# A change to a kernel

A Trainium2 kernel in Tile for eight cores. Each change is traced through the code before it is run; then its result is given, and at the end why.

## The inputs

From the reference program:

~~~python
kernel_name = 'mk_adj_ffn_d1_adj_r2_12a894'
_drawn_inputs = setup_float32
def setup_float32(seed: int=0):
    np.random.seed(seed)
    _w = jnp.asarray
    def _rec_inputs():
        import jax
        import jax.numpy as jnp
        _gk = jax.random.key(0)
        x = -0.0005207 + 1.001 * jax.random.normal(jax.random.fold_in(_gk, 1), (4096, 128), jnp.float32)
        _a = jax.random.bernoulli(jax.random.fold_in(_gk, 2), 0.00195312, (4096, 4096))
        _af = _a.astype(jnp.float32)
        adj = _af
        return (x, adj)
    x, adj = _rec_inputs()
    def _L0_gnn_setup():
        import jax, jax.numpy as jnp
        import numpy as np
        N, M, D = (4096, 4096, 128)
        GAMMA = 0.1
        NEG = -9000000000000000.0
        XAVIER_GAIN = 1.414
        key = jax.random.key(0)
        k1, k2, k3, k4, k5 = jax.random.split(key, 5)
        input1 = jax.random.normal(k1, (N, D), dtype=jnp.float32)
        input2 = jax.random.normal(k2, (M, D), dtype=jnp.float32)
        adj = (jax.random.uniform(k3, (N, M)) < 0.004).astype(jnp.float32)
        std = XAVIER_GAIN * float(np.sqrt(2.0 / (D + 1)))
        a1 = jax.random.normal(k4, (D, 1), dtype=jnp.float32) * std
        a2 = jax.random.normal(k5, (D, 1), dtype=jnp.float32) * std
        return {'input1': input1, 'input2': input2, 'adj': adj, 'a1': a1, 'a2': a2}
    _L0_gnn_all = _L0_gnn_setup()
    _L0_gnn_in = {k: v for k, v in _L0_gnn_all.items() if k in ('input2', 'a1', 'a2')}
    del _L0_gnn_all
    def _L0_ffn_setup():
        import jax, jax.numpy as jnp
        import numpy as np
        IN_CH = 128
        OUT_CH = 128
        key = jax.random.key(0)
        kx, kw, kb = jax.random.split(key, 3)
        x = jax.random.normal(kx, (8, 2048, IN_CH), dtype=jnp.float32)
        bound = 1.0 / np.sqrt(IN_CH)
        weight = jax.random.uniform(kw, (OUT_CH, IN_CH), dtype=jnp.float32, minval=-bound, maxval=bound)
        bias = jax.random.uniform(kb, (OUT_CH,), dtype=jnp.float32, minval=-bound, maxval=bound)
        return {'x': x, 'weight': weight, 'bias': bias}
    _L0_ffn_all = _L0_ffn_setup()
    _L0_ffn_in = {k: v for k, v in _L0_ffn_all.items() if k in ('weight', 'bias')}
    del _L0_ffn_all
    return {'x': x, 'adj': adj, 'L0_gnn_input2': _L0_gnn_in['input2'], 'L0_gnn_a1': _L0_gnn_in['a1'], 'L0_gnn_a2': _L0_gnn_in['a2'], 'L0_ffn_weight': _L0_ffn_in['weight'], 'L0_ffn_bias': _L0_ffn_in['bias']}
def setup_float32(seed=0):
    import zlib
    import numpy as np
    out = dict(_drawn_inputs(seed))
    spreads = {}
    factors = {'L0_ffn_bias': 3.466}
    for name, (base, spread) in spreads.items():
        noise = np.random.default_rng([zlib.crc32(name.encode()), seed]).standard_normal(out[name].shape)
        drawn = base * np.exp(spread * noise) if base else spread * noise
        out[name] = jnp.asarray(drawn.astype(out[name].dtype))
    for name, factor in factors.items():
        out[name] = (out[name] * factor).astype(out[name].dtype)
    return out
def setup_inputs():
    return {k: jnp.asarray(v).astype(jnp.bfloat16) for k, v in setup_float32(0).items()}
~~~

## The kernel

This version passes the check below.

~~~python
import math
import concourse.bass as bass
import concourse.tile as tile
from concourse import mybir
from concourse.masks import make_identity
BF = mybir.dt.bfloat16
F32 = mybir.dt.float32
I32 = mybir.dt.int32
ALU = mybir.AluOpType
ACT = mybir.ActivationFunctionType
AX = mybir.AxisListType
ET = mybir.EngineType
PSUM = bass.MemoryType.PSUM
N_IT = 4
N_JT = 32
LOG_SCALE = 72.0 * math.log(2.0)
LN_EPS = 1e-5
T_LIMIT = 20.0
RHO_LIMIT = 2.0 ** 25
NEG_BIG = -3.0e38
N_J1 = 24
POOL_U = range(25, 32)
HALVES = ((0, 0), (0, 1), (0, 2), (0, 3), (1, 0), (1, 1), (1, 2), (2, 0), (2, 1), (2, 2), (3, 0), (3, 1), (3, 2))
def input_shard_spec():
    return {
        "x": (("core_a", "core_b", "hbm"), None),
        "adj": (("core_a", "core_b", "hbm"), None),
    }
def kernel(tc, ins, outs):
    nc = tc.nc
    x, adj, vin = ins["x"], ins["adj"], ins["L0_gnn_input2"]
    a1, a2, wf, bias = ins["L0_gnn_a1"], ins["L0_gnn_a2"], ins["L0_ffn_weight"], ins["L0_ffn_bias"]
    out = outs[0]
    with (
        tc.tile_pool(name="const", bufs=1) as cp,
        tc.tile_pool(name="big", bufs=1) as bp,
        tc.tile_pool(name="work", bufs=2) as wp,
        tc.tile_pool(name="dram", bufs=1, space=bass.MemoryType.DRAM) as dp,
        tc.tile_pool(name="tp", bufs=3, space=PSUM) as tpp,
        tc.tile_pool(name="acc", bufs=1, space=PSUM) as accp,
        tc.tile_pool(name="misc", bufs=1, space=PSUM) as mp,
        tc.manual_schedule(engines={ET.PE, ET.DVE, ET.Activation, ET.SP, ET.Pool}),
    ):
        nc.scalar.preload_act_table_set("natural_log_exp_and_others")
        xs = cp.tile([128, N_IT, 128], BF, name="xs")
        nc.sync.dma_start(out=xs[:], in_=x[:, :].rearrange("(t p) d -> p t d", p=128))
        a1s = cp.tile([128, 1], BF, name="a1s")
        a2s = cp.tile([128, 1], BF, name="a2s")
        nc.scalar.dma_start(out=a1s[:], in_=a1[:, :])
        nc.scalar.dma_start(out=a2s[:], in_=a2[:, :])
        ws = cp.tile([128, 128], BF, name="ws")
        nc.scalar.dma_start(out=ws[:], in_=wf[:, :])
        bs = cp.tile([1, 128], BF, name="bs")
        vr = [bp.tile([128, 8, 128], BF, name=f"vr{g}") for g in range(4)]
        ar = {(it, g): bp.tile([128, 1024], BF, name=f"ar{it}_{g}") for it, g in HALVES}
        a2h = bp.tile([128, 12, 256], BF, name="a2h")
        def load_v(g):
            nc.sync.dma_start(out=vr[g][:], in_=vin[g * 1024:(g + 1) * 1024, :].rearrange("(p b) d -> p b d", b=8))
        def load_a(it, g):
            nc.sync.dma_start(out=ar[it, g][:], in_=adj[it * 128:(it + 1) * 128, g * 1024:(g + 1) * 1024])
        def load_a2():
            src = adj[128:512, 3072:4096].rearrange("(c p) (r f) -> r p c f", p=32, r=4)
            for r in range(4):
                nc.sync.dma_start(out=a2h[r * 32:(r + 1) * 32], in_=src[r])
        load_v(0)
        load_a(0, 0)
        load_v(1)
        load_v(2)
        load_v(3)
        for it, g in HALVES[1:10]:
            load_a(it, g)
        load_a2()
        for it, g in HALVES[10:]:
            load_a(it, g)
        nc.sync.dma_start(out=bs[:], in_=bias[:].rearrange("(a d) -> a d", a=1))
        warm = cp.tile([128, 128], BF, name="warm")
        nc.vector.memset(warm[:], 1.0)
        ones = cp.tile([128, 512], BF, name="ones")
        nc.vector.memset(ones[:], 1.0)
        nls = cp.tile([128, 1], F32, name="nls")
        nc.vector.memset(nls[:], -LOG_SCALE)
        epsc = cp.tile([128, 1], F32, name="epsc")
        nc.vector.memset(epsc[:], LN_EPS)
        tiny = cp.tile([128, 1], F32, name="tiny")
        nc.vector.memset(tiny[:], 1e-30)
        ident = cp.tile([128, 128], BF, name="ident")
        make_identity(nc, ident[:])
        identf = cp.tile([128, 128], F32, name="identf")
        make_identity(nc, identf[:])
        va = []
        for g in range(4):
            vg = bp.tile([128, 8, 130], BF, name=f"va{g}")
            nc.gpsimd.memset(vg[:, :, 128:130], 1.0)
            va.append(vg)
        wm = accp.tile([128, 512], F32, name="wm", tag="acc2")
        for _ in range(28):
            nc.tensor.matmul(wm[:, 0:128], lhsT=warm[:], rhs=warm[:], start=True, stop=True)
        ea = cp.tile([128, N_JT], F32, name="ea")
        eb = cp.tile([128, N_JT], F32, name="eb")
        t_all = cp.tile([128, N_JT], F32, name="t_all")
        tps = mp.tile([128, N_JT], F32, name="tps", tag="m")
        vq = [vr[g][:] for g in range(4)]
        tvs, vTs = {}, {}
        def v_trans(g):
            tvs[g] = tpp.tile([128, 1024], BF, name="tv", tag="tp")
            for b in range(8):
                nc.tensor.transpose(tvs[g][:, b * 128:(b + 1) * 128], vq[g][:, b, :], ident[:])
        def v_evac(g, on_act):
            vTs[g] = wp.tile([128, 1024], BF, name="vT")
            if on_act:
                nc.scalar.activation(vTs[g][:], tvs[g][:], ACT.Copy)
            else:
                nc.vector.tensor_copy(out=vTs[g][:], in_=tvs[g][:])
        def v_dot(g):
            for b in range(8):
                jt = g * 8 + b
                nc.tensor.matmul(tps[:, jt:jt + 1], lhsT=vTs[g][:, b * 128:(b + 1) * 128], rhs=a2s[:],
                                 start=(jt == 0), stop=(b == 7), skip_group_check=True)
        def v_exp(h):
            hs = slice(h * 16, (h + 1) * 16)
            nc.scalar.activation(ea[:, hs], tps[:, hs], ACT.Exp, bias=nls[:])
            nc.scalar.activation(eb[:, hs], tps[:, hs], ACT.Exp, bias=nls[:], scale=0.2)
        def v_aug(g):
            nc.gpsimd.tensor_copy(out=va[g][:, :, 0:128], in_=vq[g])
        aT = [bp.tile([128, N_J1 if it else N_JT, 128], BF, name=f"aT{it}") for it in range(N_IT)]
        aTx = bp.tile([128, N_JT - N_J1, 384], BF, name="aTx")
        tpa, accs = {}, {}
        def a_trans(k):
            src = ar[HALVES[k]][:].rearrange("p (k b) -> p b k", b=8)
            tpa[k] = tpp.tile([128, 1024], BF, name="tpa", tag="tp")
            for b in range(8):
                nc.tensor.transpose(tpa[k][:, b * 128:(b + 1) * 128], src[:, b, :], ident[:])
        def a_evac(k):
            it, g = HALVES[k]
            nc.scalar.activation(aT[it][:, g * 8:(g + 1) * 8, :].rearrange("p a b -> p (a b)"), tpa[k][:], ACT.Copy)
        def a_trans2():
            for b in range(8):
                nc.vector.transpose(out=aTx[:, b, :], in_=a2h[:, :, b::8])
        def product(it, jts, lhs, reg, first, last):
            if it not in accs:
                accs[it] = accp.tile([128, 512], F32, name=f"acc{it}", tag=f"acc{it}")
            for jt in jts:
                nc.tensor.matmul(accs[it][:, reg * 256:reg * 256 + 129], lhsT=lhs(jt),
                                 rhs=va[jt // 8][:, jt % 8, 0:129],
                                 start=(first and jt == 0), stop=(last and jt == N_JT - 1), skip_group_check=True)
        def agg(k):
            it, g = HALVES[k]
            product(it, range(g * 8, g * 8 + 8), lambda jt: aT[it][:, jt, :], 0, True, True)
        def agg2(it):
            product(it, range(N_J1, N_JT), lambda jt: aTx[:, jt - N_J1, it * 128 - 128:it * 128], 0, True, True)
        a1r = cp.tile([128, 128], BF, name="a1r")
        a1f = cp.tile([128, 1], F32, name="a1f")
        st = cp.tile([128, N_IT, 6], F32, name="st")
        mv = cp.tile([128, N_IT, 2], F32, name="mv")
        rs = cp.tile([128, N_IT], F32, name="rs")
        xn = cp.tile([128, N_IT, 128], BF, name="xn")
        xT = cp.tile([128, 512], BF, name="xT")
        rho = cp.tile([128, 512], BF, name="rho")
        chk = cp.tile([128, 2], F32, name="chk")
        s_bc = cp.tile([128, 512], F32, name="s_bc")
        xmb = cp.tile([128, N_IT, 128], F32, name="xmb")
        x0 = cp.tile([128, N_IT, 128], F32, name="x0")
        us = (bp.tile([128, N_J1, 512], BF, name="u1"), bp.tile([128, N_JT - N_J1, 512], BF, name="u2"))
        def u(jt):
            return us[jt // N_J1][:, jt % N_J1, :]
        def upper(jts):
            for jt in jts:
                eng = nc.gpsimd if jt in POOL_U else nc.vector
                eng.tensor_scalar(out=u(jt), in0=rho[:], scalar1=ea[:, jt:jt + 1], scalar2=eb[:, jt:jt + 1],
                                  op0=ALU.mult, op1=ALU.max)
        for t in range(N_IT):
            nc.vector.bn_stats(out=st[:, t, :], in_=xs[:, t, :])
        for t in range(N_IT):
            nc.vector.bn_aggr(out=mv[:, t, :], in_=st[:, t, :])
        nc.scalar.activation(rs[:], mv[:, :, 1], ACT.Ln, bias=epsc[:])
        nc.scalar.activation(rs[:], rs[:], ACT.Exp, scale=-0.5)
        wst = cp.tile([128, 1], F32, name="wst")
        wc = cp.tile([128, 128], BF, name="wc")
        nc.scalar.activation(wc[:], ws[:], ACT.Copy, scale=1.0 / 128.0, accum_out=wst[:])
        nc.gpsimd.tensor_scalar(out=wc[:], in0=ws[:], scalar1=wst[:], scalar2=None, op0=ALU.subtract)
        nc.vector.tensor_copy(out=a1f[:], in_=a1s[:])
        nc.vector.tensor_scalar(out=a1r[:], in0=ones[:, 0:128], scalar1=a1f[:], scalar2=None, op0=ALU.mult)
        v_trans(0)
        v_evac(0, False)
        a_trans(0)
        a_evac(0)
        v_trans(1)
        v_dot(0)
        for g in range(4):
            v_aug(g)
        for it in range(N_IT):
            nc.gpsimd.tensor_scalar(out=x0[:, it, :], in0=xs[:, it, :], scalar1=mv[:, it, 0:1], scalar2=None,
                                    op0=ALU.subtract)
        for t in range(N_IT):
            nc.vector.tensor_scalar(out=xn[:, t, :], in0=xs[:, t, :], scalar1=mv[:, t, 0:1], scalar2=rs[:, t:t + 1],
                                    op0=ALU.subtract, op1=ALU.mult)
        tx = tpp.tile([128, 1024], BF, name="tx", tag="tp")
        for t in range(N_IT):
            nc.tensor.transpose(tx[:, t * 128:(t + 1) * 128], xn[:, t, :], ident[:])
        nc.vector.tensor_copy(out=xT[:], in_=tx[:, 0:512])
        v_evac(1, False)
        v_trans(2)
        sp = accp.tile([128, 512], F32, name="sp", tag="acc3")
        nc.tensor.matmul(sp[:], lhsT=a1r[:], rhs=xT[:], start=True, stop=True)
        nc.scalar.activation(rho[:], sp[:], ACT.Exp, scale=0.8, accum_out=chk[:, 0:1])
        agg(0)
        v_dot(1)
        v_exp(0)
        v_evac(2, False)
        a_trans(1)
        a_evac(1)
        v_trans(3)
        v_dot(2)
        upper(range(0, 2))
        v_evac(3, False)
        a_trans(2)
        a_evac(2)
        v_dot(3)
        v_exp(1)
        nc.scalar.activation(t_all[:], tps[:], ACT.Copy)
        agg(1)
        upper(POOL_U)
        upper(range(2, 12))
        okc = cp.tile([128, 2], BF, name="okc")
        flag = cp.tile([1, 1], I32, name="flag")
        nc.vector.tensor_reduce(out=chk[:, 1:2], in_=t_all[:], axis=AX.X, op=ALU.max, apply_absolute_value=True)
        nc.vector.tensor_scalar(out=okc[:, 0:1], in0=chk[:, 1:2], scalar1=T_LIMIT, scalar2=None, op0=ALU.is_le)
        nc.vector.scalar_tensor_tensor(out=okc[:, 1:2], in0=chk[:, 0:1], scalar=RHO_LIMIT, in1=okc[:, 0:1],
                                       op0=ALU.is_le, op1=ALU.mult)
        upper(range(12, POOL_U[0]))
        wT = cp.tile([128, 128], BF, name="wT")
        bb = cp.tile([128, 128], F32, name="bb")
        misc = None
        n_h = len(HALVES)
        for k in range(3, n_h):
            a_trans(k)
            agg(k - 1)
            a_evac(k)
            if k == 6:
                nc.scalar.activation(s_bc[:], sp[:], ACT.Copy)
                misc = mp.tile([128, 512], F32, name="misc", tag="m")
                nc.tensor.matmul(misc[0:1, 0:1], lhsT=okc[:, 1:2], rhs=ones[:, 0:1], start=True, stop=False,
                                 skip_group_check=True)
                nc.tensor.matmul(misc[:, 128:256], lhsT=ones[0:1, 0:128], rhs=bs[:], start=False, stop=True,
                                 skip_group_check=True)
                nc.scalar.activation(bb[:], misc[:, 128:256], ACT.Copy)
                tw = tpp.tile([128, 1024], BF, name="tw", tag="tp")
                nc.tensor.transpose(tw[:, 0:128], wc[:], ident[:])
                nc.scalar.activation(wT[:], tw[:, 0:128], ACT.Copy)
                nc.vector.tensor_scalar(out=flag[:], in0=misc[0:1, 0:1], scalar1=127.5, scalar2=None, op0=ALU.is_lt)
        agg(n_h - 1)
        unsafe = nc.values_load(flag[0:1, 0:1], engines=[ET.DVE, ET.SP, ET.Activation], min_val=0, max_val=1)
        with tc.If(unsafe > 0):
            t_dram = dp.tile([4096], F32, name="t_dram")
            m_dram = dp.tile([512], F32, name="m_dram")
            with tc.tile_pool(name="slow", bufs=1) as fp:
                nc.sync.dma_start(out=t_dram[:].rearrange("(g p b) -> p g b", p=128, b=8),
                                  in_=t_all[:].rearrange("p (g b) -> p g b", b=8))
                t_bc = fp.tile([128, 1024], F32, name="t_bc")
                rows = fp.tile([128, 1024], BF, name="rows")
                pen = fp.tile([128, 1024], F32, name="pen")
                mt = fp.tile([128, N_IT, 4], F32, name="mt")
                for g in range(4):
                    gs = slice(g * 1024, (g + 1) * 1024)
                    nc.sync.dma_start(out=t_bc[:], in_=t_dram[gs].rearrange("(a n) -> a n", a=1).broadcast_to([128, 1024]))
                    for it in range(N_IT):
                        nc.sync.dma_start(out=rows[:], in_=adj[it * 128:(it + 1) * 128, gs])
                        nc.vector.tensor_scalar(out=pen[:], in0=rows[:], scalar1=0.0, scalar2=NEG_BIG,
                                                op0=ALU.is_le, op1=ALU.mult)
                        nc.vector.tensor_tensor(out=pen[:], in0=pen[:], in1=t_bc[:], op=ALU.add)
                        nc.vector.tensor_reduce(out=mt[:, it, g:g + 1], in_=pen[:], axis=AX.X, op=ALU.max)
                mt2 = fp.tile([128, N_IT], F32, name="mt2")
                nc.vector.tensor_reduce(out=mt2[:], in_=mt[:], axis=AX.X, op=ALU.max)
                nc.sync.dma_start(out=m_dram[:].rearrange("(t p) -> p t", p=128), in_=mt2[:])
                m = fp.tile([128, 512], F32, name="m")
                nc.sync.dma_start(out=m[:], in_=m_dram[:].rearrange("(a n) -> a n", a=1).broadcast_to([128, 512]))
                nc.vector.tensor_tensor(out=m[:], in0=m[:], in1=s_bc[:], op=ALU.add)
                nc.vector.scalar_tensor_tensor(out=m[:], in0=m[:], scalar=0.2, in1=m[:], op0=ALU.mult, op1=ALU.max)
                for jt in range(N_JT):
                    z = fp.tile([128, 512], F32, name="z")
                    nc.vector.tensor_scalar(out=z[:], in0=s_bc[:], scalar1=t_all[:, jt:jt + 1], scalar2=None, op0=ALU.add)
                    nc.vector.scalar_tensor_tensor(out=z[:], in0=z[:], scalar=0.2, in1=z[:], op0=ALU.mult, op1=ALU.max)
                    nc.vector.tensor_tensor(out=z[:], in0=z[:], in1=m[:], op=ALU.subtract)
                    nc.vector.tensor_scalar(out=z[:], in0=z[:], scalar1=0.0, scalar2=-200.0, op0=ALU.min, op1=ALU.max)
                    nc.scalar.activation(u(jt), z[:], ACT.Exp, bias=nls[:])
        ys, qs = {}, {}
        def epi_y(it):
            qs[it] = wp.tile([128, 2], F32, name="q", bufs=4)
            ys[it] = wp.tile([128, 128], F32, name="y", bufs=4)
            nc.scalar.activation(ys[it][:], accs[it][:, 0:128], ACT.Copy, scale=0.9)
            nc.scalar.activation(qs[it][:, 0:1], accs[it][:, 128:129], ACT.Ln, scale=0.1, bias=tiny[:])
            nc.scalar.activation(qs[it][:, 0:1], qs[it][:, 0:1], ACT.Exp, scale=-1.0)
            nc.gpsimd.tensor_tensor(out=ys[it][:], in0=ys[it][:], in1=x0[:, it, :], op=ALU.add)
        mine = bp.tile([128, N_IT, 128], BF, name="mine")
        every = bp.tile([128, N_IT, 1024], BF, name="every")
        w = [bp.tile([128, N_JT, 128], BF, name=f"w{it}") for it in range(N_IT)]
        def weights(it):
            nc.vector.tensor_tensor(out=w[it][:, 0:N_J1, :], in0=aT[it][:, 0:N_J1, :],
                                    in1=us[0][:, :, it * 128:(it + 1) * 128], op=ALU.min)
        def weights2(it):
            a = aT[0][:, N_J1:, :] if it == 0 else aTx[:, :, it * 128 - 128:it * 128]
            nc.vector.tensor_tensor(out=w[it][:, N_J1:, :], in0=a, in1=us[1][:, :, it * 128:(it + 1) * 128], op=ALU.min)
        def att(it, jts):
            product(it, jts, lambda jt: w[it][:, jt, :], 1, False, True)
        J1, J2 = range(N_J1), range(N_J1, N_JT)
        zs, fs, rss, svs, zTs = {}, {}, {}, {}, {}
        incs = []
        def epi_z(it):
            num, den = accs[it][:, 256:384], accs[it][:, 384:385]
            q = qs[it]
            nc.vector.tensor_scalar(out=q[:, 1:2], in0=den, scalar1=2.0 ** -110, scalar2=q[:, 0:1],
                                    op0=ALU.max, op1=ALU.mult)
            nc.vector.reciprocal(out=q[:, 1:2], in_=q[:, 1:2])
            z = zs[it] = wp.tile([128, 128], F32, name="z")
            nc.vector.scalar_tensor_tensor(out=z[:], in0=num, scalar=q[:, 1:2], in1=ys[it][:], op0=ALU.mult, op1=ALU.add)
            sv = svs[it] = wp.tile([128, 8], F32, name="sv")
            nc.vector.bn_stats(out=sv[:, 0:6], in_=z[:])
            nc.vector.bn_aggr(out=sv[:, 6:8], in_=sv[:, 0:6])
            nc.gpsimd.tensor_tensor(out=xmb[:, it, :], in0=z[:], in1=xmb[:, it, :], op=ALU.add)
        def epi_t(it):
            t = tpp.tile([128, 512], F32, name="zT", tag="tp")
            nc.tensor.transpose(t[:, 0:128], zs[it][:], identf[:])
            zT = zTs[it] = wp.tile([128, 128], BF, name="zTs")
            nc.scalar.activation(zT[:], t[:, 0:128], ACT.Copy)
            r = rss[it] = wp.tile([128, 1], F32, name="rr")
            nc.scalar.activation(r[:], svs[it][:, 7:8], ACT.Ln, bias=epsc[:])
            nc.scalar.activation(r[:], r[:], ACT.Exp, scale=-0.5)
        def epi_f(it):
            f = fs[it] = mp.tile([128, 512], F32, name="f", tag="m")
            nc.tensor.matmul(f[:, 0:128], lhsT=zTs[it][:], rhs=wT[:], start=True, stop=True)
        with tc.collective(replica_groups=[list(range(8))], shared_outs=[every[:]], sems=N_IT) as cc:
            def epi_o(it):
                nc.vector.scalar_tensor_tensor(out=mine[:, it, :], in0=fs[it][:, 0:128], scalar=rss[it][:],
                                               in1=xmb[:, it, :], op0=ALU.mult, op1=ALU.add)
                incs.append(cc.remote_dma_broadcast_einops(every[:, it], mine[:, it], remote_sem=cc.sems[it],
                                                           repeat="R (a b) f -> S (R a) (b f)", sizes={"a": 16, "b": 8}))
            epi_y(0)
            for it in range(N_IT):
                nc.gpsimd.tensor_scalar(out=xmb[:, it, :], in0=bb[:], scalar1=mv[:, it, 0:1], scalar2=None, op0=ALU.add)
            weights(0)
            weights(1)
            a_trans2()
            weights(2)
            weights2(0)
            weights2(1)
            weights(3)
            att(0, J1)
            agg2(1)
            epi_y(1)
            att(1, J1)
            agg2(2)
            agg2(3)
            epi_y(2)
            epi_y(3)
            att(0, J2)
            epi_z(0)
            weights2(2)
            att(1, J2)
            epi_t(0)
            epi_z(1)
            weights2(3)
            att(2, J1)
            epi_f(0)
            epi_o(0)
            epi_t(1)
            att(2, J2)
            epi_f(1)
            epi_o(1)
            epi_z(2)
            att(3, J1)
            epi_t(2)
            att(3, J2)
            epi_f(2)
            epi_o(2)
            epi_z(3)
            epi_t(3)
            epi_f(3)
            epi_o(3)
            for it in range(N_IT):
                cc.wait_inc(cc.sems[it], incs[it], acquire=[every[:, it]])
                nc.sync.dma_start(out=out[:, :].rearrange("(r t a b) d -> t r a (b d)", r=8, a=16, b=8)[it],
                                  in_=every[:, it])
~~~

## The check

Each version is built for the chip and then run in the instruction-level simulator with its race detector on. The run must end, and the outputs must be finite and agree with the reference within bounds. A version can fail by a data race, a semaphore race, a deadlock, NaN or inf, wrong values, a read of memory that it has not written, or a refusal by the build. The simulator fills memory that was never written with NaN and refuses most reads of bytes that still belong to an earlier tile. Tile gives a tile its slot at its first write; tiles of one tag take their slots in the order in which the code first writes them, while other ready work may be reordered; a deadlock over slots is found when the kernel is built.

## Change 1, to the kernel above

~~~diff
--- before.py
+++ after.py
@@ -51,6 +51,7 @@
         ws = cp.tile([128, 128], BF, name="ws")
         nc.scalar.dma_start(out=ws[:], in_=wf[:, :])
         bs = cp.tile([1, 128], BF, name="bs")
+        nc.scalar.dma_start(out=bs[:], in_=bias[:].rearrange("(a d) -> a d", a=1))
         vr = [bp.tile([128, 8, 128], BF, name=f"vr{g}") for g in range(4)]
         ar = {(it, g): bp.tile([128, 1024], BF, name=f"ar{it}_{g}") for it, g in HALVES}
         a2h = bp.tile([128, 12, 256], BF, name="a2h")
@@ -72,7 +73,6 @@
         load_a2()
         for it, g in HALVES[10:]:
             load_a(it, g)
-        nc.sync.dma_start(out=bs[:], in_=bias[:].rearrange("(a d) -> a d", a=1))
         warm = cp.tile([128, 128], BF, name="warm")
         nc.vector.memset(warm[:], 1.0)
         ones = cp.tile([128, 512], BF, name="ones")
@@ -215,10 +215,10 @@
         v_evac(3, False)
         a_trans(2)
         a_evac(2)
+        agg(1)
         v_dot(3)
         v_exp(1)
         nc.scalar.activation(t_all[:], tps[:], ACT.Copy)
-        agg(1)
         upper(POOL_U)
         upper(range(2, 12))
         okc = cp.tile([128, 2], BF, name="okc")
@@ -227,16 +227,21 @@
         nc.vector.tensor_scalar(out=okc[:, 0:1], in0=chk[:, 1:2], scalar1=T_LIMIT, scalar2=None, op0=ALU.is_le)
         nc.vector.scalar_tensor_tensor(out=okc[:, 1:2], in0=chk[:, 0:1], scalar=RHO_LIMIT, in1=okc[:, 0:1],
                                        op0=ALU.is_le, op1=ALU.mult)
-        upper(range(12, POOL_U[0]))
         wT = cp.tile([128, 128], BF, name="wT")
         bb = cp.tile([128, 128], F32, name="bb")
         misc = None
         n_h = len(HALVES)
-        for k in range(3, n_h):
+        def t_and_a(k):
             a_trans(k)
-            agg(k - 1)
+            agg(k - 2)
             a_evac(k)
-            if k == 6:
+        for k in range(3, 8):
+            if k > 3:
+                t_and_a(k)
+            else:
+                a_trans(k)
+                a_evac(k)
+            if k == 5:
                 nc.scalar.activation(s_bc[:], sp[:], ACT.Copy)
                 misc = mp.tile([128, 512], F32, name="misc", tag="m")
                 nc.tensor.matmul(misc[0:1, 0:1], lhsT=okc[:, 1:2], rhs=ones[:, 0:1], start=True, stop=False,
@@ -247,8 +252,9 @@
                 tw = tpp.tile([128, 1024], BF, name="tw", tag="tp")
                 nc.tensor.transpose(tw[:, 0:128], wc[:], ident[:])
                 nc.scalar.activation(wT[:], tw[:, 0:128], ACT.Copy)
-                nc.vector.tensor_scalar(out=flag[:], in0=misc[0:1, 0:1], scalar1=127.5, scalar2=None, op0=ALU.is_lt)
-        agg(n_h - 1)
+        upper(range(12, 20))
+        nc.vector.tensor_scalar(out=flag[:], in0=misc[0:1, 0:1], scalar1=127.5, scalar2=None, op0=ALU.is_lt)
+        upper(range(20, POOL_U[0]))
         unsafe = nc.values_load(flag[0:1, 0:1], engines=[ET.DVE, ET.SP, ET.Activation], min_val=0, max_val=1)
         with tc.If(unsafe > 0):
             t_dram = dp.tile([4096], F32, name="t_dram")
@@ -334,40 +340,44 @@
                                                in1=xmb[:, it, :], op0=ALU.mult, op1=ALU.add)
                 incs.append(cc.remote_dma_broadcast_einops(every[:, it], mine[:, it], remote_sem=cc.sems[it],
                                                            repeat="R (a b) f -> S (R a) (b f)", sizes={"a": 16, "b": 8}))
-            epi_y(0)
-            for it in range(N_IT):
-                nc.gpsimd.tensor_scalar(out=xmb[:, it, :], in0=bb[:], scalar1=mv[:, it, 0:1], scalar2=None, op0=ALU.add)
             weights(0)
             weights(1)
             a_trans2()
+            for it in range(N_IT):
+                nc.gpsimd.tensor_scalar(out=xmb[:, it, :], in0=bb[:], scalar1=mv[:, it, 0:1], scalar2=None, op0=ALU.add)
+            for k in range(8, n_h):
+                t_and_a(k)
+                if k == 9:
+                    epi_y(0)
+                if k > 9:
+                    att(0, J1[(k - 10) * 8:(k - 9) * 8])
+            agg(n_h - 2)
+            agg(n_h - 1)
+            att(1, J1)
             weights(2)
             weights2(0)
             weights2(1)
             weights(3)
-            att(0, J1)
-            agg2(1)
-            epi_y(1)
-            att(1, J1)
-            agg2(2)
-            agg2(3)
-            epi_y(2)
-            epi_y(3)
+            weights2(2)
+            for it in range(1, N_IT):
+                agg2(it)
+            for it in range(1, N_IT):
+                epi_y(it)
             att(0, J2)
             epi_z(0)
-            weights2(2)
+            weights2(3)
             att(1, J2)
+            epi_z(1)
+            att(2, J1)
             epi_t(0)
-            epi_z(1)
-            weights2(3)
-            att(2, J1)
+            att(2, J2)
             epi_f(0)
             epi_o(0)
             epi_t(1)
-            att(2, J2)
+            epi_z(2)
+            att(3, J1)
             epi_f(1)
             epi_o(1)
-            epi_z(2)
-            att(3, J1)
             epi_t(2)
             att(3, J2)
             epi_f(2)
~~~

### Trace

1. The diff, hunk by hunk.
 - `bs` load: moves from the end of the `nc.sync` queue to the `nc.scalar` queue, after `ws`.
 - `agg(1)`: moves ahead of `v_dot(3)` (bank `acc0`, `va[1]`, `aT[0]`).
 - `upper(range(12, 25))`: split into 12..19 and 20..24, both after the loop, with the `flag` write between them.
 - Loop: `range(3, n_h)` becomes `range(3, 8)`, with `agg` lagging by two; the misc block moves from k=6 to k=5 (tags `m`, `tp`).
 - Halves 8..12 (transpose, product, evacuation) move behind the `tc.If`, into the collective block; `accs[2]` and `accs[3]` (tags `acc2`, `acc3`) are now created there.
 - `epi_y(0)`, the `xmb` fill, `att`, `agg2`, `weights2` and the `epi_*` calls are reordered.

2. `bs`. The new DMA writes all of `bs[1,128]` before its one reader, the matmul with `rhs=bs[:]`. The Trainium skill lists ACT as an HWDGE issuer, so a plain load there is legal, and Tile makes the matmul wait for it. Closed.

3. `agg(1)` before `v_dot(3)`. It reads `aT[0][:, 8:16]`, filled by `a_evac(1)`, and `va[1]`, filled on Pool by `v_aug(1)`; both are issued earlier. Could PE stall on something behind it? `a_evac(1)` needs only `a_trans(1)`. `v_dot(3)` then needs `v_evac(3)` on DVE, which sits behind `upper(range(0, 2))`, which needs `v_exp(0)`, which needs `v_dot(0)` and `v_dot(1)`. All of these precede it on PE, so there is no cycle.

4. Count of `agg`. Before the loop: 0 and 1. k=3 does none; k=4 gives 2, k=5 gives 3, k=6 gives 4, k=7 gives 5. In the second loop k=8 gives 6, k=9 gives 7, k=10 gives 8, k=11 gives 9, k=12 gives 10. Then `agg(n_h - 2)` is 11 and `agg(n_h - 1)` is 12. All thirteen occur once. `t_and_a(4)` runs `agg(2)`, whose `a_evac(2)` is earlier; every later trip reads an evacuation two trips old.

5. Misc block at k=5. `misc` takes the single `m` slot after `tps`, whose last reader is the `t_all` copy on ACT, earlier. The flag matmul needs `okc`: DVE gets there after `upper(range(2, 12))` and the reduction of `t_all`, neither depending on PE work after k=5. ACT waits in `bb` for misc, then in `wT` for `tw`; PE issues both without needing a later ACT operation. `tw` takes the slot of `tpa[3]` (order tpa3, tpa4, tpa5, tw), evacuated at k=3. Closed.

6. `flag` now follows `upper(range(12, 20))` on DVE. It still reads `misc[0:1, 0:1]` before `values_load`. Could ACT's `bb` copy and this DVE read of the same bank collide? The Trainium skill's PSUM page counts read against read as a collision, but both touch one tile, and Tile serializes two engines on one bank within a tensor. No later tile takes tag `m` until `epi_f(0)`, well after both readers. Closed.

7. `u` coverage: 0..1, 2..11, 12..19, 20..24 on DVE and 25..31 on Pool make 32. All are issued before the `If`, whose slow path overwrites `u` on ACT; the moved lines therefore cannot overwrite slow-path values.

8. Halves 8..12 after the `If`. Does the `If` body use `aT`, `accs` or a `tp` tile? It uses `t_all`, `s_bc`, `adj`, `nls`, `u` and its own pools. `sp` is copied into `s_bc` at k=5, before `accs[3]` claims `acc3` in `agg(10)`. `wm`, holding `acc2`, has only matmul writes, issued at the start, so `accs[2]` in `agg(7)` gets its slot. Closed.

9. `weights(0)` and `weights(1)` precede the second loop. They read `aT[0][:, 0:24]` (k=0..2) and `aT[1]` (k=4,5,6). The first loop evacuates through k=7, so both are whole. `weights(2)` needs k=7,8,9 and `weights(3)` k=10,11,12; both follow the second loop. `weights2(0)` reads `aT[0][:, 24:]`, from k=3. `weights2(1..3)` and `agg2` read `aTx`, written by `a_trans2`, which stands before the loop.

10. `att(0, J1[...])`: k=10 gives 0..7, k=11 gives 8..15, k=12 gives 16..23. All of J1 once. `att(1, J1)`, `att(2, J1)`, `att(3, J1)` and all four J2 calls remain.

11. Accumulation bits. Could a `first_mm` clear a region-1 partial sum? `start=(first and jt == 0)` fires only in `agg(0)`, `agg(4)`, `agg(7)` and `agg(10)`, one per accumulator bank. `att(0)` begins at k=10, `att(1)` after `agg(12)`, and `att(2)` and `att(3)` later still. Each start precedes its bank's `att`, so columns 256:385 have clear bits when the first `att` arrives: overwrite, then add. Closed.

12. New order: `att(1, J1)` runs before `agg2(1)` and `epi_y(1)`. Region 1 of `acc1` is then unfinished while ACT reads columns 0:129. Is that a fault? Region 0 has had jt 0..31 by then, and the bits are not changed by ACT reads. The Trainium skill states that a synchronised read in the middle of a group is allowed, and Tile orders the ACT read against PE on this bank. `skip_group_check=True` is set on every matmul in `product`. The values are right.

13. `epi_y(0)` at k=9 reads `acc0` after `agg(3)` (k=5). PE's `att(0, 0..7)` at k=10 waits for it. ACT reaches it after `a_evac(9)`, which needs only `a_trans(9)`. Its Pool add uses `x0`, filled long before, and follows the `xmb` fill, which needs `bb`, from k=5. No cycle.

14. DVE against PE in the tail. DVE order: `weights(2)`, `weights2(0)`, `weights2(1)`, `weights(3)`, `weights2(2)`, `epi_z(0)`, `weights2(3)`, `epi_z(1)`, `epi_o(0)`, `epi_z(2)`, `epi_o(1)`. PE order: `agg2(1..3)`, `att(0,J2)`, `att(1,J2)`, `att(2,J1)`, transpose 0, `att(2,J2)`, `epi_f(0)`, transpose 1, `att(3,J1)`, `epi_f(1)`. `epi_z(2)` needs `att(2,J2)`, issued before `epi_f(0)`. `epi_f(1)` needs the `m` slot back from `epi_o(0)`, which precedes `epi_z(2)` on DVE. `att(3,J2)` needs `weights2(3)`, already past. No cycle.

15. Two-slot tags. `z` and `sv` of it=2 take the slots of it=0: the readers on other engines are the Pool add, transpose 0 and the `Ln` in `epi_t(0)`, all written before `epi_z(2)`. `rr` and `zTs` of it=2 wait for `epi_o(0)` and `epi_f(0)`, both earlier. it=3 reuses the slots of it=1, whose readers also come before. `q` and `y` have four slots for four tiles. `zT` of it=0..2 takes the `tp` slots freed by `a_evac(10..12)`, and it=3 the one freed by the ACT copy in `epi_t(0)`. Closed.

16. Collective: `cc.sems[it]` still receives one broadcast per `it`, appended in order 0..3, and each wait names its own `incs[it]`. `mine` and `every` keep their accesses. No tile was added or enlarged, and PSUM stays at 3 + 4 + 1 = 8 banks.

17. Weighing. No step left a fault. The riskiest new access is `epi_y(1)` reading `acc1` with region 1 half accumulated; it closes on `start=(first and jt == 0)`, which cannot fire again there, and on Tile's bank ordering. The forecast is a pass.

Verdict before the run: it passes the check (chance of passing: 90 in 100).

### Result

The version passed the check.

## Why change 1 passed

A near version read memory that it had not written, or went out of bounds:

~~~text
concourse.bass_interp.WorkerFailure: Worker process crashed during simulation: 1 (exit code 1), 2 (exit code 1), 3 (exit code 1), 4 (exit code 1), 5 (exit code 1), 6 (exit code 1), 7 (exit code 1), 8 (exit code 1)
Worker 1 raised RuntimeError: Attempt to read data for sbuf tensor aT2_229 (id: 45) accessed memory that's partially uninitialized
(The other workers' errors are in this exception's `raised`, and on stderr.)
~~~

From that version to this one:

~~~diff
--- before.py
+++ after.py
@@ -344,9 +344,4 @@
             weights(1)
             a_trans2()
-            weights(2)
-            weights2(0)
-            weights2(1)
-            weights(3)
-            weights2(2)
             for it in range(N_IT):
                 nc.gpsimd.tensor_scalar(out=xmb[:, it, :], in0=bb[:], scalar1=mv[:, it, 0:1], scalar2=None, op0=ALU.add)
@@ -360,4 +355,9 @@
             agg(n_h - 1)
             att(1, J1)
+            weights(2)
+            weights2(0)
+            weights2(1)
+            weights(3)
+            weights2(2)
             for it in range(1, N_IT):
                 agg2(it)
~~~

The place most easily broken is the read in `weights(2)`: `in0=aT[it][:, 0:N_J1, :]`, blocks 0 to 23 of `aT[2]`. Only `a_evac(k)` writes those blocks, for `HALVES` 7, 8 and 9, eight blocks each. The first loop, `for k in range(3, 8)`, ends after k=7, so only blocks 0 to 7 exist there. Blocks 8 to 23 come from the second loop, `for k in range(8, n_h)`. In the passing version `weights(2)` and `weights(3)` stand after that loop and after `att(1, J1)`, so all 24 blocks are written first.

The near version had `weights(2)` directly after `a_trans2()`, ahead of the second loop. Its message names `aT2_229` as "partially uninitialized", which matches 8 of 24 blocks filled. `weights(3)` was early too, with none of `aT[3]` (k=10 to 12) written; the run stopped before showing that. `weights2(0)`, `weights2(1)` and `weights2(2)` moved with them but read `aT[0]` blocks 24 to 31 and `aTx`, already written.

The deciding rule is in the check's text and the message: most reads of bytes never written are refused, and this one was. A dependency can order a read only after a write that the code has already issued.

The trace in hindsight. Step 9 decided it: "`weights(2)` needs k=7,8,9 and `weights(3)` k=10,11,12; both follow the second loop". Recounted against `HALVES`, that is exact, and it is the point on which the near version failed. Step 17 ranked `epi_y(1)` reading `acc1` as the riskiest access; the recorded failure concerned `aT[2]` instead, though step 9 had already closed that. The pass settles, for the simulator, the doubts on the lagged `agg`, the `acc1` read while its second region is unfinished, and slot cycles in the tail. Bank behaviour on a chip was not run.

To carry over. When a producer loop is split and its later trips move behind other work, list for each consumer the loop indices that fill its whole slice, and check that the consumer is issued after the last of them.
